# A change to a kernel

A Trainium2 kernel in raw Bass. Each change is traced through the code before it is run; then its result is given, and at the end why.

## The inputs

The reference program's inputs, by name, type and shape:

~~~text
x: float32 [8, 128, 128]
ctx_1024: float32 [8, 128, 128]
mask_BxSxS2_ik1: int32 [8, 128, 128]
L0_attn_w_q: float32 [16, 64, 128]
L0_attn_w_k: float32 [16, 64, 128]
L0_attn_w_v: float32 [16, 64, 128]
L0_attn_w_o: float32 [128, 1024]
L0_xattn_Wq: float32 [128, 128]
L0_xattn_bq: float32 [128]
L0_xattn_Wk: float32 [128, 128]
L0_xattn_bk: float32 [128]
L0_xattn_Wv: float32 [128, 128]
L0_xattn_bv: float32 [128]
L0_xattn_Wo: float32 [128, 128]
L0_xattn_bo: float32 [128]
L0_ffn_router_w: float32 [8, 128]
L0_ffn_w_gate: float32 [8, 256, 128]
L0_ffn_w_up: float32 [8, 256, 128]
L0_ffn_w_down: float32 [8, 128, 256]
~~~

## The kernel

This version passes the check below. Parts that the changes do not touch are left out, as marked.

~~~python
from contextlib import ExitStack
import concourse.bass as bass
from concourse import mybir
F32 = mybir.dt.float32
F32R = mybir.dt.float32r
BF16 = mybir.dt.bfloat16
I32 = mybir.dt.int32
ALU = mybir.AluOpType
ACT = mybir.ActivationFunctionType
AX_X = mybir.AxisListType.X
P = 128
EPS = 1e-5
NEG = -1e30
JITTER2 = 0.02
def head_order(H):
    return [[8 * (g // 2) + g % 2 + 2 * i for i in range(4)] for g in range(H // 4)]
def spread(ap, axis, count):
    wide = ap.unsqueeze(axis)
    shape = list(wide.shape)
    shape[axis] = count
    return wide.broadcast_to(shape)
def build_decoder(nc, x, xT, ctxT, mask, wqT, wkT, wvT, woT, cwqT, cwkT, cwvT, cwoT, cbq, cbk, cbv, cbo,
                  parts, routerT, gateT, upT, down, out):
    B, S, D = x.shape
    H, DQ = 16, 64
    HC, DC = 16, 8
    E = routerT.shape[1]
    F = gateT.shape[1] // E
    NG = H // 4
    FB = F // P
    KB = E * FB
    CH = 256
    NCH = B * S // CH
    TB = CH // P
    WP = E * F // B
    GROUPS = head_order(H)
    ORDER = [("s", 0), ("s", 1), ("s", 2), ("c", 0), ("s", 3), ("c", 1), ("c", 2), ("c", 3)]
    CROSS_ONLY = [("c", j) for j in range(4)]
    AT_X2, AT_LOGITS, AT_CAT, AT_OUT = 1, 2, (3, 6), 7
    AT_K_FIRST = (0, 2)
    AT_X2_LAST, AT_LOGITS_LAST = 0, 0
    FILL = {(B, "ccat"): [0], (B, "out"): [1], (B, "x1"): [2], (B, "q"): [3, 4], (B, 0): [5, 6], (B, 1): [7],
            (B, 2): [8], (B, 3): [9], (B, 4): [10, 11], (B + 1, "ccat"): [12, 13], (B + 1, "out"): [14, 15, 16, 17],
            (B + 1, 0): [18, 19]}
    NFILL = 20
    assert sum(FILL.values(), []) == list(range(NFILL))
    def fill(n, place, work):
        for i in FILL.get((n, place), ()) if isinstance(n, int) else ():
            work(i)
    W_PARTS = [(0, slice(0, 512)), (1, slice(0, 512)), (0, slice(512, 1024)), (1, slice(512, 1024)), (2, slice(0, 1024))]
    W_SCALE = (DQ ** -0.5, 1.0, 1.0)
    WIDE = 10
    assert (S, D, H * DQ, HC * DC) == (P, P, 1024, D)
    with ExitStack() as ctx:
        def sb(name, shape, dt=F32):
            return ctx.enter_context(nc.sbuf_tensor(name, shape, dt))
        def sem(name):
            return ctx.enter_context(nc.semaphore(name))
        x_tok = sb("x_tok", [P, B, D])
        xT_all = sb("xT_all", [P, (B + 2) * S])
        ctxT_all = sb("ctxT_all", [P, (B + 2) * S])
        mask_add = sb("mask_add", [P, B, S], BF16)
        raw = sb("raw", [P, 2 * E * F])
        w_raw = raw[:, 0:3 * H * DQ].rearrange("p (a c) -> p a c", a=3)
        gu_raw = raw[:].rearrange("p (a c) -> p a c", a=2)
        w_hi = sb("w_hi", [P, 3, H * DQ], F32R)
# ... lines 67 to 79 left out
        gu_lo = sb("gu_lo", [P, 2, E * F], F32R)
        down_sb = sb("down_sb", [P, KB, D])
        ident = sb("ident", [P, P])
        causal = sb("causal", [P, P], BF16)
# ... lines 84 to 97 left out
        mv1 = sb("mv1", [P, 4])
        x1 = sb("x1", [P, D])
        ctx_cur = sb("ctx_cur", [P, 2 * S])
        ctx_hi = sb("ctx_hi", [P, 2 * S], F32R)
# ... lines 102 to 118 left out
        rsum_c = sb("rsum_c", [P, HC])
        ccat = sb("ccat", [P, HC, DC])
        ccatT = sb("ccatT", [P, S])
        res2 = sb("res2", [P, D])
# ... lines 123 to 135 left out
        NS = 4
        silu = probs_s[:].rearrange("p a h t -> p (a h t)").rearrange("p (a t) -> p a t", a=NS)
        hid = [raw[:].rearrange("p (k t) -> p k t", k=KB), qkT[:].rearrange("p a k t -> p (a k) t")]
        free_s = probsT_s[:].rearrange("p a h t -> p (a h t)")
        acc = free_s[:, 0:2 * TB * D].rearrange("p (c a d) -> p c a d", c=2, a=TB)
        y_out = free_s[:, 2 * TB * D:3 * TB * D].rearrange("p (a d) -> p a d", a=TB)
        keep1, keep2, hot1, hot2, s2 = [
            probs_c[:].rearrange("p a h t -> p (a h t)")[:, i * B * E:(i + 1) * B * E].rearrange("p (b e) -> p b e", b=B)
            for i in range(5)]
        stat3 = sb("stat3", [P, TB, 6])
        mv3 = sb("mv3", [P, TB, 4])
        bank = [ctx.enter_context(nc.psum_tensor(f"bank{i}", [P, 512], F32)) for i in range(8)]
        SA, SB_, SC, TA, TB_, TC, OS, OC = bank
        SCORES = (SA, SB_, SC)
        TURNED = (TA, TB_, TC)
        def q_bank(do_self):
            return SC if do_self else SB_
        def k_banks(first):
            return (OC, OC) if first else (SC, TC)
        Y_BANK = [TA, TB_, OS]
        def gu_bank(i):
            return (OS, TC, SC)[i % 3] if i < NFILL else (SA, SB_, SC, TC)[i % 4]
        ld_xT, ld_xT_rest, ld_wq, ld_wk, ld_wq_rest, ld_wk_rest, ld_wv, ld_cwqk, ld_x, ld_ctx, ld_mask, ld_wo, ld_cw, ld_gu, ld_down = [
            sem(f"ld_{n}") for n in "xT xT_rest wq wk wq_rest wk_rest wv cwqk x ctx mask wo cw gu down".split()]
        cw_ready = sem("cw_ready")
        stored = sem("stored")
        consts = sem("consts")
        mask_set = sem("mask_set")
        ones_set = sem("ones_set")
        w_hi_done = sem("w_hi_done")
        w_lo_done = sem("w_lo_done")
        gu_split = sem("gu_split")
        (x_split, qk_proj, qk_evac, v_proj, v_evac, rec_s, cat_norm, catT_ps, catT_evac, wo_s, res1_done, stat1_done,
         aggr1_done, var1_done, pow1_done, x1_ready) = [sem(n) for n in (
             "x_split qk_proj qk_evac v_proj v_evac rec_s cat_norm catT_ps catT_evac wo_s res1_done stat1_done "
             "aggr1_done var1_done pow1_done x1_ready").split()]
        scored = {k: sem(f"scored_{k}") for k in "sc"}
        maxed = {k: sem(f"maxed_{k}") for k in "sc"}
        exped = {k: sem(f"exped_{k}") for k in "sc"}
        turned = {k: sem(f"turned_{k}") for k in "sc"}
        turned_evac = {k: sem(f"turned_evac_{k}") for k in "sc"}
        mixed = {k: sem(f"mixed_{k}") for k in "sc"}
        (ctx_ready, ctx_copied, mask_ready, ck_proj, cv_proj, ck_evac, cv_evac, x1T_ps, x1T_evac, cq_proj, cq_evac, k_hi_done,
# ... lines 179 to 181 left out
        (ccatT_ps, ccatT_evac, wo_c, res2_done, stat2_done, aggr2_done, var2_done, pow2_done, x2_ready, x2T_ps,
         x2T_evac, logit_ps, logit_evac, x2_split) = [sem(n) for n in (
             "ccatT_ps ccatT_evac wo_c res2_done stat2_done aggr2_done var2_done pow2_done x2_ready x2T_ps "
             "x2T_evac logit_ps logit_evac x2_split").split()]
        (r_step, r_exp_in, r_exp, dense_ready, w_cur_set, acc_set, gated, silued, gate_done, hid_done, down_ps, combined, chained,
         stat3_done, aggr3_done, var3_done, pow3_done, y_ready) = [sem(n) for n in (
             "r_step r_exp_in r_exp dense_ready w_cur_set acc_set gated silued gate_done hid_done down_ps combined chained "
             "stat3_done aggr3_done var3_done pow3_done y_ready").split()]
        def groups(n, do_self):
            return [(k, g, n if k == "s" else n - 1) for k, g in (ORDER if do_self else CROSS_ONLY)]
        def banks(i, do_self):
            return (SCORES[i % 3], TURNED[i % 3]) if do_self else (SCORES[i % 2], TURNED[i % 2])
        def wait(eng, s, value):
            if not isinstance(value, int) or value > 0:
                eng.wait_ge(s, value)
        def wait_apart(eng, *waits):
            waits = [(s, v if isinstance(v, int) else eng.snap(eng.to_reg(v), min_val=0)) for s, v in waits]
            eng.wait_ge(consts, 2)
            for s, v in waits:
                wait(eng, s, v)
        def slots(eng, slot):
            slot(0, 0, True, False, False)
            slot(1, 1, True, True, False)
            with eng.Fori(1, B // 2) as pair:
                slot(pair * 2, 0, True, True, True)
                slot(pair * 2 + 1, 1, True, True, True)
            slot(B, 0, False, True, True)
            slot(B + 1, 1, False, False, True)
# ... lines 210 to 240 left out
        def _(pool):
            def split_x(n):
                wait_apart(pool, (v_proj, 2 * n), (ld_xT if isinstance(n, int) and n == 0 else ld_xT_rest, 16))
                src = xT_all[:, bass.ds(n * S, 2 * S)]
                pool.tensor_copy(x_hi[:], src).then_inc(x_split, 1)
                wait_apart(pool, (x_split, n + 1))
                pool.tensor_tensor(x_lo[:], src, x_hi[:].bitcast(F32), ALU.subtract).then_inc(x_split, 1)
            def split_ctx(n):
                wait_apart(pool, (ck_proj, n), (ld_ctx, 16))
                src = ctxT_all[:, bass.ds(n * S, 2 * S)]
                pool.tensor_copy(ctx_hi[:], src).then_inc(ctx_ready, 1)
                wait_apart(pool, (ctx_ready, n + 1))
                pool.tensor_tensor(ctx_lo[:], src, ctx_hi[:].bitcast(F32), ALU.subtract).then_inc(ctx_ready, 1)
# ... lines 254 to 262 left out
            pool.affine_select(out=ident[:], in_=ident[:], compare_op=ALU.not_equal, fill=1.0,
                               base=0, pattern=[[-1, P]], channel_multiplier=1)
            pool.affine_select(out=causal[:], in_=causal[:], compare_op=ALU.is_ge, fill=NEG,
                               base=0, pattern=[[-1, P]], channel_multiplier=1).then_inc(consts, 1)
            split_x(0)
# ... lines 268 to 277 left out
            def slot(n, odd, do_self, do_cross, do_post):
                m, l = n - 1, n - 2
                if do_cross:
                    pool.wait_ge(x1_ready, m + 1)
                    wait(pool, res2_done, m)
                    pool.tensor_tensor(x1bo[:], x1[:], cbrow[:, 1, :], ALU.add).then_inc(x1bo_done, 1)
                if do_post:
                    pool.wait_ge(var2_done, l + 1)
                    pool.tensor_tensor(mv2[:, 3:4], mv2[:, 2:3], minus_half[:, 0:1], ALU.pow).then_inc(pow2_done, 1)
                if do_self:
# ... lines 288 to 293 left out
                    if odd:
                        split_x(n + 1)
                        split_ctx(n + 1)
                    else:
                        wait_apart(pool, (cv_proj, n))
                        pool.tensor_copy(ctx_cur[:], ctxT_all[:, bass.ds(n * S, 2 * S)]).then_inc(ctx_copied, 2)
# ... lines 300 to 320 left out
        def _(act):
# ... lines 322 to 328 left out
            def exp(kind, g, n):
                masked, probs, nmax = (masked_s, probs_s, nmax_s) if kind == "s" else (masked_c, probs_c, nmax_c)
                act.wait_ge(maxed[kind], NG * n + g + 1)
                wait(act, turned[kind], NG * n + g - 1)
                for i in range(4):
                    last = act.activation(probs[:, g % 2, i, :], masked[:, g % 2, i, :], ACT.Exp, scale=-1.0,
                                          bias=nmax[:, 4 * g + i:4 * g + i + 1])
                last.then_inc(exped[kind], 1)
            def gate(i):
                act.wait_ge(gated, i + 1)
                wait(act, hid_done, i - NS + 1)
                g = gu_bank(i)[:, 0:CH]
                if i < NFILL:
                    act.activation(silu[:, i % NS, :], g, ACT.Tanh, scale=0.5).then_inc(silued, 1)
                else:
                    act.activation(silu[:, i % NS, :], g, ACT.Silu).then_inc(silued, 1)
            def slot(n, odd, do_self, do_cross, do_post):
                m, l = n - 1, n - 2
                def evac_qk(p):
                    act.wait_ge(qk_proj, 4 * n + p + 1)
                    act.copy(qkT[:, :, p, :], (SA, SB_)[p % 2][:].rearrange("p (a c) -> p a c", a=2)).then_inc(qk_evac, 1)
                def evac_x1T():
                    act.wait_ge(x1T_ps, m + 1)
                    act.copy(x1T[:], TB_[:, 0:S]).then_inc(x1T_evac, 1)
                def round_q():
                    if do_cross:
                        act.wait_ge(cq_evac, m + 1)
                        wait(act, stack_q, m)
                        act.activation(q_hi[:], q_f[:], ACT.Copy, scale=part[:, 0:1]).then_inc(q_hi_done, 1)
                def evac_v(c, b):
                    act.wait_ge(v_proj, 2 * n + c + 1)
                    act.copy(v_sb[:, 8 * c:8 * c + 8, 0:DQ], b[:].rearrange("p (h v) -> p h v", v=DQ)).then_inc(v_evac, 1)
                order = groups(n, do_self)
                live = {"s": do_self, "c": do_cross}
                def at(i):
                    if i < len(order) and live[order[i][0]]:
                        exp(*order[i])
                first = isinstance(n, int) and n == 0
                def evac_k(a):
                    wait(act, stack_k, n)
                    if first:
                        act.wait_ge(ld_cw, 128)
                        act.wait_ge(cw_ready, 3)
                    act.wait_ge(ck_proj, n + a + 1)
                    for c in range(2):
                        s = 2 * a + c
                        last = act.activation(k_f[:, s, :], k_banks(first)[a][:, c * 2 * S:(c + 1) * 2 * S], ACT.Identity,
                                              bias=cb[:, 1, s:s + 1])
                    last.then_inc(ck_evac, 1)
                def round_k():
                    act.wait_ge(ck_evac, n + 2)
                    act.activation(k_hi[:], k_f[:], ACT.Copy, scale=part[:, 1:2]).then_inc(k_hi_done, 2)
                if do_self and not odd:
                    evac_qk(0)
                    evac_qk(1)
                    if not first:
                        evac_k(0)
                    evac_qk(2)
                    if not first:
# ... lines 388 to 394 left out
                    evac_qk(7)
                    at(0)
                elif do_cross and odd:
                    at(0)
                    evac_x1T()
                elif do_cross:
                    fill(n, "ccat", gate)
                    fill(n, "out", gate)
                    evac_x1T()
                    fill(n, "x1", gate)
                    round_q()
                    fill(n, "q", gate)
                    at(0)
                elif do_self and odd:
                    at(0)
                if not do_cross and do_post:
                    fill(n, "ccat", gate)
                    fill(n, "out", gate)
                if do_self:
                    wait(act, mixed["s"], NG * n)
                    if first:
                        act.wait_ge(ones_set, 1)
                    evac_v(0, OS)
                    at(1)
                    if odd:
                        round_q()
                    evac_v(1, TC)
                if do_self and not odd and not first:
                    round_k()
                def evac_turned_c(i):
                    if i in range(len(order)) and order[i][0] == "c" and do_cross:
                        g = order[i][1]
                        act.wait_ge(turned["c"], NG * m + g + 1)
                        wait(act, mixed["c"], NG * m + g - 1)
                        act.copy(probsT_c[:, g % 2].rearrange("p h t -> p (h t)"),
                                 banks(i, do_self)[1][:]).then_inc(turned_evac["c"], 1)
                for i in range(len(order) + 1):
                    if do_self:
                        if i >= 2:
                            at(i)
                        evac_turned_c(i - 1)
                    else:
                        at(i + 1)
                        evac_turned_c(i)
                    if i == (AT_X2 + 1 if do_self else AT_X2_LAST) and do_post:
                        act.wait_ge(x2T_ps, l + 1)
                        act.copy(x2T_cur[:], OC[:, 0:S]).then_inc(x2T_evac, 1)
                    if first and i in AT_K_FIRST:
                        evac_k(AT_K_FIRST.index(i))
                        if i == AT_K_FIRST[1]:
                            round_k()
                    fill(n, i, gate)
            slots(act, slot)
            for i in range(NFILL, 2 * KB):
                gate(i)
                if i == NFILL + 11:
                    act.wait_ge(r_exp_in, 1)
                    act.activation(r_a[:, 4:6].rearrange("p a b e -> p (a b e)"),
                                   r_a[:, 0:2].rearrange("p a b e -> p (a b e)"), ACT.Exp).then_inc(r_exp, 1)
            for i in range(2 * KB, NCH * KB):
                gate(i)
        @block.vector
        def _(dve):
            dve.memset(v_sb[:], 1.0)
            dve.memset(cv[:], 1.0).then_inc(ones_set, 1)
            dve.wait_ge(ones_set, 1)
            for done, (i, cols) in enumerate(W_PARTS):
                dve.wait_ge(w_hi_done, done + 1)
                dve.scalar_tensor_tensor(out=w_lo[:, i, cols], in0=w_raw[:, i, cols], scalar=W_SCALE[i],
                                         in1=w_hi[:, i, cols].bitcast(F32), op0=ALU.mult,
                                         op1=ALU.subtract).then_inc(w_lo_done, 1)
            def group_max(kind, g, n, b):
                masked, nmax, add = (masked_s, nmax_s, causal) if kind == "s" else (masked_c, nmax_c, mask_cur)
                waits = [(scored[kind], NG * n + g + 1), (exped[kind], NG * n + g - 1)]
                if kind == "c" and g == 0:
                    waits.append((mask_ready, n + 1))
                wait_apart(dve, *waits)
                for i in range(4):
                    last = dve.tensor_tensor_reduce(
                        out=masked[:, g % 2, i, :], in0=b[:, i * S:(i + 1) * S], in1=add[:], scale=-1.0,
                        scalar=3e38, op0=ALU.add, op1=ALU.min, accum_out=nmax[:, 4 * g + i:4 * g + i + 1])
                last.then_inc(maxed[kind], 1)
            def evac_turned(kind, g, n, b):
                if kind == "c":
                    return
                dve.wait_ge(turned["s"], NG * n + g + 1)
                wait(dve, mixed["s"], NG * n + g - 1)
                dve.tensor_copy(probsT_s[:, g % 2].rearrange("p h t -> p (h t)"), b[:]).then_inc(turned_evac["s"], 1)
            def normalise_s(g, n):
                o = OS[:, 0:4 * (DQ + 1)].rearrange("p (h v) -> p h v", h=4)
                dve.wait_ge(mixed["s"], NG * n + g + 1)
                r = rsum_s[:, 4 * g:4 * g + 4]
                dve.reciprocal(r, o[:, :, DQ]).then_inc(rec_s, 1)
                dve.wait_ge(rec_s, NG * n + g + 1)
                dve.tensor_tensor(cat[:, g], o[:, :, 0:DQ], spread(r, 2, DQ),
                                  ALU.mult).then_inc(cat_norm, 1)
            def evac_catT(a, n):
                dve.wait_ge(catT_ps, 2 * n + a + 1)
                dve.tensor_copy(catT[:, 4 * a:4 * a + 4, :].rearrange("p c t -> p (c t)"), TC[:]).then_inc(catT_evac, 1)
            def statistics(res, stat, mv, sems, n):
                res_done, stat_done, aggr_done, var_done = sems
                dve.wait_ge(res_done, n + 1)
                dve.bn_stats(stat, res).then_inc(stat_done, 1)
                wait_apart(dve, (stat_done, n + 1))
                dve.bn_aggr(mv[:, 0:2], stat).then_inc(aggr_done, 1)
                dve.wait_ge(aggr_done, n + 1)
                dve.tensor_scalar(mv[:, 2:3], mv[:, 1:2], EPS, None, ALU.add).then_inc(var_done, 1)
            def hidden(i):
                c, k = i // KB, i % KB
                dve.wait_ge(silued, i + 1)
                wait(dve, down_ps, (c - 2) * E + k // FB + 1 if c >= 2 else 0)
                b, t = gu_bank(i), silu[:, i % NS, :]
                if i < NFILL:
                    dve.scalar_tensor_tensor(out=t, in0=t, scalar=1.0, in1=b[:, 0:CH], op0=ALU.add,
                                             op1=ALU.mult).then_inc(gate_done, 1)
                    dve.wait_ge(gate_done, i + 1)
                    dve.scalar_tensor_tensor(out=hid[c % 2][:, k, :], in0=t, scalar=0.5, in1=b[:, CH:2 * CH],
                                             op0=ALU.mult, op1=ALU.mult).then_inc(hid_done, 1)
                else:
                    dve.tensor_tensor(hid[c % 2][:, k, :], t, b[:, CH:2 * CH], ALU.mult).then_inc(hid_done, 1)
            def slot(n, odd, do_self, do_cross, do_post):
                m, l = n - 1, n - 2
                order = groups(n, do_self)
                live = {"s": do_self, "c": do_cross}
                def at(i, f):
                    if 0 <= i < len(order) and live[order[i][0]]:
                        f(*order[i], banks(i, do_self)[f is evac_turned])
                def normalise_x2():
                    dve.wait_ge(pow2_done, l + 1)
                    dve.tensor_scalar(x2_cur[:], res2[:], mv2[:, 0:1], mv2[:, 3:4], ALU.subtract,
                                      ALU.mult).then_inc(x2_ready, 1)
                def stack_of_q():
                    dve.wait_ge(q_hi_done, m + 1)
                    wait(dve, scored["c"], NG * m)
                    dve.scalar_tensor_tensor(out=q_stack[:], in0=q_f[:], scalar=part[:, 2:3], in1=q_hi[:].bitcast(F32),
                                             op0=ALU.mult, op1=ALU.add).then_inc(stack_q, 1)
                if odd:
                    at(0, group_max)
                if do_post:
                    dve.wait_ge(ccatT_ps, l + 1)
                    dve.tensor_copy(ccatT[:], TB_[:, 0:S]).then_inc(ccatT_evac, 1)
                    fill(n, "ccat", hidden)
                if odd:
                    at(1, group_max)
                if do_post:
                    dve.wait_ge(wo_c, l + 1)
                    dve.wait_ge(x1bo_done, l + 1)
                    dve.tensor_tensor(res2[:], OC[:, 0:D], x1bo[:], ALU.add).then_inc(res2_done, 1)
                    statistics(res2[:], stat2[:], mv2, (res2_done, stat2_done, aggr2_done, var2_done), l)
                    fill(n, "out", hidden)
                if do_cross:
                    if not do_post:
                        dve.wait_ge(cw_ready, 4)
                    dve.wait_ge(cq_proj, m + 1)
                    dve.tensor_tensor(q_f[:], q_bank(do_self)[:].rearrange("p (s t) -> p s t", s=4), spread(cbq_sb[:], 2, S),
                                      ALU.add).then_inc(cq_evac, 1)
                fill(n, "x1", hidden)
                if do_cross and odd:
                    dve.wait_ge(cv_proj, m + 2)
                    dve.wait_ge(ld_cw, 128)
                    wait(dve, mixed["c"], NG * m)
                    for a in range(2):
                        last = dve.tensor_tensor(cv[:, a * HC:(a + 1) * HC, 0:DC],
                                                 TB_[:, a * D:(a + 1) * D].rearrange("p (h v) -> p h v", v=DC),
                                                 cbrow[:, 0, :].rearrange("p (h v) -> p h v", v=DC), ALU.add)
                    last.then_inc(cv_evac, 2)
                if do_self and not odd:
                    at(0, group_max)
                    at(1, group_max)
                if do_cross:
                    stack_of_q()
                if not do_self:
                    normalise_x2()
                if not do_self:
                    at(0, group_max)
                    at(1, group_max)
                fill(n, "q", hidden)
                for i in range(len(order) + 1):
                    at(i, evac_turned)
                    at(i + 2, group_max)
                    if i == AT_X2 - 1 and do_post and do_self:
                        normalise_x2()
                    if i >= 1 and order[i - 1][0] == "s" and do_self:
                        normalise_s(order[i - 1][1], n)
                    if i in AT_CAT and do_self:
                        evac_catT(AT_CAT.index(i), n)
                    if i < len(order):
                        fill(n, i, hidden)
                    if i == (AT_LOGITS if do_self else AT_LOGITS_LAST) and do_post:
                        dve.wait_ge(logit_ps, l + 1)
                        dve.tensor_copy(logits[:, bass.ds(l, 1), :].rearrange("p a e -> p (a e)"),
                                        OC[:, 0:E]).then_inc(logit_evac, 1)
                if do_self and not odd:
                    dve.wait_ge(k_hi_done, n + 2)
                    wait(dve, scored["c"], NG * n)
                    dve.scalar_tensor_tensor(out=k_stack[:], in0=k_f[:], scalar=part[:, 3:4], in1=k_hi[:].bitcast(F32),
                                             op0=ALU.mult, op1=ALU.add).then_inc(stack_k, 2)
                if do_self:
                    dve.wait_ge(wo_s, n + 1)
                    dve.wait_ge(ld_x, 16)
                    dve.tensor_tensor(res1[:], OS[:, 0:D], x_tok[:, bass.ds(n, 1), :].rearrange("p a d -> p (a d)"),
                                      ALU.add).then_inc(res1_done, 1)
                    statistics(res1[:], stat1[:], mv1, (res1_done, stat1_done, aggr1_done, var1_done), n)
                if do_cross:
                    o = OC[:, 0:HC * (DC + 1)].rearrange("p (h v) -> p h v", h=HC)
                    dve.wait_ge(mixed["c"], NG * m + NG)
                    dve.reciprocal(rsum_c[:], o[:, :, DC]).then_inc(rec_c, 1)
                    dve.wait_ge(rec_c, m + 1)
                    dve.tensor_tensor(ccat[:], o[:, :, 0:DC], spread(rsum_c[:], 2, DC),
                                      ALU.mult).then_inc(ccat_norm, 1)
                fill(n, len(order), hidden)
                if do_self:
                    dve.wait_ge(pow1_done, n + 1)
                    wait(dve, x1T_ps, n)
                    wait(dve, x1bo_done, n)
                    dve.tensor_scalar(x1[:], res1[:], mv1[:, 0:1], mv1[:, 3:4], ALU.subtract,
                                      ALU.mult).then_inc(x1_ready, 1)
            slots(dve, slot)
            steps = [0]
            def step(ins):
                steps[0] += 1
                ins.then_inc(r_step, 1)
                two, third = (steps[0] - 1) // 3, (steps[0] - 1) % 3
                if third < 2 and NFILL + 2 * two + third < 2 * KB:
                    hidden(NFILL + 2 * two + third)
                dve.wait_ge(r_step, steps[0])
            s = logits[:]
            m1, i1, z1, z2 = (r_m[:, i, :] for i in range(4))
            d1, d2, t, u, e1, e2 = (r_a[:, i] for i in range(6))
            def wide(v):
                return spread(v, 2, E)
            tt = dve.tensor_tensor
            dve.wait_ge(logit_evac, B)
            def one_hot(dst, scores, top):
                step(tt(dst, scores, wide(top), ALU.is_equal))
                step(tt(dst, dst, pos[:], ALU.mult))
                step(dve.tensor_reduce(i1, dst, AX_X, ALU.min))
                step(tt(dst, pos[:], wide(i1), ALU.is_equal))
            def far(dst, diff, top):
                step(dve.scalar_tensor_tensor(out=dst, in0=s, scalar=-1.0, in1=s, op0=ALU.mult, op1=ALU.max))
                step(tt(dst, dst, wide(top), ALU.max))
                step(dve.scalar_tensor_tensor(out=dst, in0=dst, scalar=-JITTER2, in1=diff, op0=ALU.mult,
                                              op1=ALU.is_le))
            step(dve.tensor_reduce(m1, s, AX_X, ALU.max))
            step(tt(d1, s, wide(m1), ALU.subtract))
            one_hot(hot1[:], s, m1)
            far(keep1[:], d1, m1)
            step(dve.scalar_tensor_tensor(out=s2[:], in0=hot1[:], scalar=NEG, in1=s, op0=ALU.mult, op1=ALU.add))
            step(dve.tensor_reduce(z1, s2[:], AX_X, ALU.max))
            step(tt(d2, s, wide(z1), ALU.subtract))
            far(keep2[:], d2, z1)
# ... lines 646 to 658 left out
            def combine(c, e):
# ... lines 660 to 663 left out
                for tb in range(TB):
                    b = c * TB + tb
                    if e == 0:
                        wait(dve, y_ready, b - 2 * TB + 1)
                    else:
                        dve.wait_ge(combined, (ce - 1) * TB + tb + 1)
                    dve.scalar_tensor_tensor(out=acc[:, c % 2, tb, :], in0=Y_BANK[ce % 3][:, tb * P:(tb + 1) * P],
                                             scalar=dense_w[:, b, e:e + 1],
                                             in1=x2_all[:, b, :] if e == 0 else acc[:, c % 2, tb, :],
                                             op0=ALU.mult, op1=ALU.add).then_inc(combined, 1)
            def statistics_of_y(c, tb):
                b = c * TB + tb
                dve.wait_ge(combined, (c * E + E - 1) * TB + tb + 1)
                dve.bn_stats(stat3[:, tb, :], acc[:, c % 2, tb, :]).then_inc(stat3_done, 1)
                dve.wait_ge(stat3_done, b + 1)
                dve.bn_aggr(mv3[:, tb, 0:2], stat3[:, tb, :]).then_inc(aggr3_done, 1)
                dve.wait_ge(aggr3_done, b + 1)
                dve.tensor_scalar(mv3[:, tb, 2:3], mv3[:, tb, 1:2], EPS, None, ALU.add).then_inc(var3_done, 1)
            def normalise_y(c, tb):
                b = c * TB + tb
                dve.wait_ge(pow3_done, b + 1)
                wait(dve, stored, 16 * TB * c)
                dve.tensor_scalar(y_out[:, tb, :], acc[:, c % 2, tb, :], mv3[:, tb, 0:1], mv3[:, tb, 3:4],
                                  ALU.subtract, ALU.mult).then_inc(y_ready, 1)
            for c in range(NCH + 1):
                for e in range(E if c < NCH else 3):
                    if c + e:
                        if e == 0:
                            combine(c - 1, E - 1)
                        elif c < NCH:
                            combine(c, e - 1)
                    if c + 2 < NCH:
                        for fb in range(FB):
                            hidden((c + 2) * KB + e * FB + fb)
                    if c and e == 1:
                        for tb in range(TB):
                            statistics_of_y(c - 1, tb)
                    if c and e == 2:
                        for tb in range(TB):
                            normalise_y(c - 1, tb)
        @block.tensor
        def _(pe):
            def split_product(dst, w, xs, start=True):
                (wh, wl), (xh, xl) = w, xs
                pe.matmul(dst, wh, xh, start=start, stop=False)
                pe.matmul(dst, wh, xl, start=False, stop=False)
                return pe.matmul(dst, wl, xh, start=False, stop=True)
            def gate_up(i):
                c, k = i // KB, i % KB
                b = gu_bank(i)
                if k == 0:
                    pe.wait_ge(x2_split, 2 * TB * (c + 1))
                    if c == 0:
                        pe.wait_ge(gu_split, 2 * B)
                wait(pe, hid_done, i - 2 if i < NFILL else i - 3)
                toks = slice(c * CH, (c + 1) * CH)
                cols = slice(k * P, (k + 1) * P)
                for a in range(2):
                    last = split_product(b[:, a * CH:(a + 1) * CH], (gu_hi[:, a, cols], gu_lo[:, a, cols]),
                                         (x2T_hi[:, toks], x2T_lo[:, toks]))
                last.then_inc(gated, 1)
            def keep_warm(times):
                for _ in range(times):
                    pe.matmul(OC[:], x_hi[:, 0:S], w_hi[:, 2, 0:512], start=True, stop=True)
            def score_s(g, n, half, b):
                if not half and g < 2:
                    pe.wait_ge(qk_evac, 4 * n + 7 + g)
                for i, h in enumerate(GROUPS[g]):
                    rows, toks = slice(64 * (h % 2), 64 * (h % 2) + 64), slice(half * S, (half + 1) * S)
                    last = pe.matmul(b[:, i * S:(i + 1) * S], qkT[rows, 0, h // 2, toks], qkT[rows, 1, h // 2, toks],
                                     start=True, stop=True)
                last.then_inc(scored["s"], 1)
            def score_c(j, m, half, b):
                if j == 0:
                    pe.wait_ge(stack_q, m + 1)
                    pe.wait_ge(stack_k, m + 2 - half)
                rows = slice(32 * j, 32 * j + 32)
                for i in range(4):
                    last = pe.matmul(b[:, i * S:(i + 1) * S], q_stack[rows, i, :],
                                     k_stack[rows, i, half * S:(half + 1) * S], start=True, stop=True)
                last.then_inc(scored["c"], 1)
            def turn(kind, g, n, b):
                probs = probs_s if kind == "s" else probs_c
                pe.wait_ge(exped[kind], NG * n + g + 1)
                for i in range(4):
                    last = pe.transpose(b[:, i * S:(i + 1) * S], probs[:, g % 2, i, :], ident[:])
                last.then_inc(turned[kind], 1)
            def mix_s(g, n):
                pe.wait_ge(turned_evac["s"], NG * n + g + 1)
                if g == 0:
                    pe.wait_ge(v_evac, 2 * n + 2)
                else:
                    pe.wait_ge(cat_norm, NG * n + g)
                for i, h in enumerate(GROUPS[g]):
                    last = pe.matmul(OS[:, i * (DQ + 1):(i + 1) * (DQ + 1)], probsT_s[:, g % 2, i, :], v_sb[:, h, :],
                                     start=True, stop=True)
                last.then_inc(mixed["s"], 1)
            def mix_c(j, m, half):
                pe.wait_ge(turned_evac["c"], NG * m + j + 1)
                for i in range(4):
                    h = 4 * j + i
                    last = pe.matmul(OC[:, h * (DC + 1):(h + WIDE) * (DC + 1)], probsT_c[:, j % 2, i, :],
                                     cv[:, half * HC + h:half * HC + h + WIDE, :].rearrange("p h v -> p (h v)"),
                                     start=True, stop=True)
                last.then_inc(mixed["c"], 1)
            def turn_cat(a, n):
                pe.wait_ge(cat_norm, NG * n + 2 * a + 2)
                for i in range(4):
                    g, half = 2 * a + i // 2, i % 2
                    last = pe.transpose(TC[:, i * P:(i + 1) * P],
                                        cat[:, g, 2 * half:2 * half + 2, :].rearrange("p h v -> p (h v)"), ident[:])
                last.then_inc(catT_ps, 1)
            def slot(n, odd, do_self, do_cross, do_post):
                m, l = n - 1, n - 2
                first = isinstance(n, int) and n == 0
                def project_qk(p):
                    b = (SA, SB_)[p % 2]
                    if p == 0:
                        pe.wait_ge(x_split, n + 2)
                        if first:
                            pe.wait_ge(consts, 2)
                    if first and p in (0, 4):
                        pe.wait_ge(w_lo_done, 2 if p == 0 else 4)
                    if p >= 2:
                        pe.wait_ge(qk_evac, 4 * n + p - 1)
                    cols = slice(p * P, (p + 1) * P)
                    for a in range(2):
                        last = split_product(b[:, a * 2 * S:(a + 1) * 2 * S], (w_hi[:, a, cols], w_lo[:, a, cols]),
                                             (x_hi[:], x_lo[:]))
                    last.then_inc(qk_proj, 1)
                def project_v(c):
                    b = (OS, TC)[c]
                    if first:
                        pe.wait_ge(w_lo_done, 5)
                    if c == 0:
                        wait(pe, res1_done, n)
                    elif not odd and not first:
                        pe.wait_ge(ck_evac, n + 2)
                    cols, toks = slice(c * 512, (c + 1) * 512), slice(odd * S, (odd + 1) * S)
                    pe.matmul(b[:], x_hi[:, toks], w_hi[:, 2, cols], start=True, stop=False)
                    pe.matmul(b[:], x_hi[:, toks], w_lo[:, 2, cols], start=False, stop=False)
                    pe.matmul(b[:], x_lo[:, toks], w_hi[:, 2, cols], start=False, stop=True).then_inc(v_proj, 1)
                def turn_ccat():
                    pe.wait_ge(ccat_norm, l + 1)
                    pe.transpose(TB_[:, 0:S], ccat[:].rearrange("p h v -> p (h v)"), ident[:]).then_inc(ccatT_ps, 1)
                def project_out_c():
                    pe.wait_ge(ccatT_evac, l + 1)
                    pe.matmul(OC[:, 0:D], ccatT[:], cwo_sb[:], start=True, stop=True).then_inc(wo_c, 1)
                def turn_x1():
                    pe.wait_ge(x1_ready, m + 1)
                    if do_post:
                        pe.wait_ge(ccatT_evac, l + 1)
                    pe.transpose(TB_[:, 0:S], x1[:], ident[:]).then_inc(x1T_ps, 1)
                def turn_x2():
                    pe.wait_ge(x2_ready, l + 1)
                    pe.transpose(OC[:, 0:S], x2_cur[:], ident[:]).then_inc(x2T_ps, 1)
                def project_kc(a):
                    b = k_banks(first)[a]
                    if first and a:
                        pe.wait_ge(ck_evac, 1)
                    pe.wait_ge(ctx_ready, n + 2)
                    if first:
                        pe.wait_ge(cw_ready, 2)
                    for c in range(2):
                        s = 2 * a + c
                        last = split_product(b[:, c * 2 * S:(c + 1) * 2 * S], (cwk_hi[:, s, :], cwk_lo[:, s, :]),
                                             (ctx_hi[:], ctx_lo[:]))
                    last.then_inc(ck_proj, 1)
                def project_vc():
                    pe.wait_ge(x1T_evac, m + 1)
                    pe.wait_ge(ctx_copied, m + 2)
                    for a in range(2):
                        last = pe.matmul(TB_[:, a * D:(a + 1) * D], ctx_cur[:, a * S:(a + 1) * S], cwv_sb[:], start=True,
                                         stop=True)
                    last.then_inc(cv_proj, 2)
                def project_qc():
                    pe.wait_ge(x1T_evac, m + 1)
                    if do_self and not odd:
                        pe.wait_ge(ck_evac, n + 1)
                    for s in range(4):
                        last = pe.matmul(q_bank(do_self)[:, s * S:(s + 1) * S], cwq_sb[:, s, :], x1T[:], start=True, stop=True)
                    last.then_inc(cq_proj, 1)
                order = groups(n, do_self)
                live = {"s": do_self, "c": do_cross}
                def score(i):
                    if i < len(order):
                        kind, g, row = order[i]
                        if i == (2 if do_self else 1) and do_cross:
                            pe.wait_ge(cq_evac, m + 1)
                        if do_cross and not do_self and i >= 2:
                            pe.wait_ge(maxed["c"], NG * m + i - 1)
                        if live[kind]:
                            (score_s if kind == "s" else score_c)(g, row, odd if kind == "s" else 1 - odd,
                                                                  banks(i, do_self)[0])
                if not odd:
                    if do_self:
                        project_qk(0)
                        project_qk(1)
                        if not first:
                            project_kc(0)
                    if do_post:
                        turn_ccat()
                        fill(n, "ccat", gate_up)
                    if do_self:
                        project_qk(2)
                        if not first:
                            project_kc(1)
                    if do_post:
                        project_out_c()
                        fill(n, "out", gate_up)
                    if do_self:
                        project_qk(3)
                    if do_cross:
                        turn_x1()
                        fill(n, "x1", gate_up)
                    if do_self:
                        project_qk(4)
                    if do_cross:
                        project_qc()
                        fill(n, "q", gate_up)
                    if do_self:
                        project_qk(5)
# ... lines 886 to 889 left out
                    if do_self:
                        project_v(0)
                        project_v(1)
                else:
                    score(0)
                    score(1)
                    if do_post:
                        turn_ccat()
                        fill(n, "ccat", gate_up)
                    if do_self:
                        project_v(0)
                    if do_post:
                        project_out_c()
                        fill(n, "out", gate_up)
                    if do_cross:
                        turn_x1()
# ... lines 906 to 910 left out
                for i in range(len(order) + 1):
# ... lines 912 to 927 left out
                    if i >= 1 and live[order[i - 1][0]]:
# ... lines 929 to 931 left out
                        if kind == "s":
                            mix_s(g, row)
                        else:
                            mix_c(g, row, 1 - odd)
                    if i in AT_CAT and do_self:
                        turn_cat(AT_CAT.index(i), n)
                    if i == (AT_X2 if do_self else AT_X2_LAST) and do_post:
                        turn_x2()
                    fill(n, i, gate_up)
                    if i == (AT_LOGITS if do_self else AT_LOGITS_LAST) and do_post:
                        pe.wait_ge(x2T_evac, l + 1)
                        pe.matmul(OC[:, 0:E], x2T_cur[:], router_sb[:], start=True, stop=True).then_inc(logit_ps, 1)
                    if i == AT_OUT and do_self:
# ... lines 945 to 947 left out
                        for k in range(2 * NG):
                            last = pe.matmul(OS[:, 0:D], catT[:, k, :], wo_sb[:, k, :], start=(k == 0),
                                             stop=(k == 2 * NG - 1))
                        last.then_inc(wo_s, 1)
            slots(pe, slot)
            def down_product(c, e):
                ce = c * E + e
                pe.wait_ge(hid_done, (ce + 1) * FB)
                wait(pe, combined, TB * (ce - 2))
                for tb in range(TB):
                    for fb in range(FB):
                        last = pe.matmul(Y_BANK[ce % 3][:, tb * P:(tb + 1) * P],
                                         hid[c % 2][:, e * FB + fb, tb * P:(tb + 1) * P], down_sb[:, e * FB + fb, :],
                                         start=(fb == 0), stop=(fb == FB - 1))
                last.then_inc(down_ps, 1)
# ... lines 963 to 971 left out
def kernel(**inputs):
# ... lines 973 to 976 left out
    B, S, D = a["x"].shape
    w_o = a["L0_attn_w_o"]
    H, DQ, _ = a["L0_attn_w_q"].shape
    E, F, _ = a["L0_ffn_w_gate"].shape
# ... lines 981 to 1012 left out
    args = [nc.dram_tensor(f"in_{k}", v.shape, mybir.dt.from_np(v.dtype), kind="ExternalInput").ap()
            for k, v in laid.items()]
    out = nc.dram_tensor("out_0", (B, S, D), F32, kind="ExternalOutput").ap()
# ... lines 1016 to 1019 left out
~~~

## The check

Each version is built for the chip and then run in the instruction-level simulator with its race detector on. The run must end, and the outputs must be finite and agree with the reference within bounds. A version can fail by a data race, a semaphore race, a deadlock, NaN or inf, wrong values, a read of memory that it has not written, or a refusal by the build. The simulator fills memory that was never written with NaN and refuses most reads of bytes that still belong to an earlier tile.

## Change 1, to the kernel above

~~~diff
--- before.py
+++ after.py
@@ -39,10 +39,10 @@
     AT_X2, AT_LOGITS, AT_CAT, AT_OUT = 1, 2, (3, 6), 7
     AT_K_FIRST = (0, 2)
     AT_X2_LAST, AT_LOGITS_LAST = 0, 0
-    FILL = {(B, "ccat"): [0], (B, "out"): [1], (B, "x1"): [2], (B, "q"): [3, 4], (B, 0): [5, 6], (B, 1): [7],
-            (B, 2): [8], (B, 3): [9], (B, 4): [10, 11], (B + 1, "ccat"): [12, 13], (B + 1, "out"): [14, 15, 16, 17],
-            (B + 1, 0): [18, 19]}
-    NFILL = 20
+    FILL = {(B, "start"): [0, 1], (B, "ccat"): [2], (B, "out"): [3], (B, "x1"): [4], (B, "q"): [5], (B, 0): [6, 7],
+            (B, 1): [8], (B, 2): [9], (B, 3): [10], (B, 4): [11, 12, 13], (B + 1, "ccat"): [14],
+            (B + 1, "out"): [15, 16, 17, 18], (B + 1, 0): [19, 20]}
+    NFILL = 21
     assert sum(FILL.values(), []) == list(range(NFILL))
     def fill(n, place, work):
         for i in FILL.get((n, place), ()) if isinstance(n, int) else ():
@@ -154,7 +154,7 @@
             return (OC, OC) if first else (SC, TC)
         Y_BANK = [TA, TB_, OS]
         def gu_bank(i):
-            return (OS, TC, SC)[i % 3] if i < NFILL else (SA, SB_, SC, TC)[i % 4]
+            return (TC, SC, OS)[i % 3] if i < NFILL else (SA, SB_, SC, TC)[i % 4]
         ld_xT, ld_xT_rest, ld_wq, ld_wk, ld_wq_rest, ld_wk_rest, ld_wv, ld_cwqk, ld_x, ld_ctx, ld_mask, ld_wo, ld_cw, ld_gu, ld_down = [
             sem(f"ld_{n}") for n in "xT xT_rest wq wk wq_rest wk_rest wv cwqk x ctx mask wo cw gu down".split()]
         cw_ready = sem("cw_ready")
@@ -363,6 +363,7 @@
                 def at(i):
                     if i < len(order) and live[order[i][0]]:
                         exp(*order[i])
+                fill(n, "start", gate)
                 first = isinstance(n, int) and n == 0
                 def evac_k(a):
                     wait(act, stack_k, n)
@@ -528,6 +529,7 @@
                     wait(dve, scored["c"], NG * m)
                     dve.scalar_tensor_tensor(out=q_stack[:], in0=q_f[:], scalar=part[:, 2:3], in1=q_hi[:].bitcast(F32),
                                              op0=ALU.mult, op1=ALU.add).then_inc(stack_q, 1)
+                fill(n, "start", hidden)
                 if odd:
                     at(0, group_max)
                 if do_post:
@@ -570,8 +572,8 @@
                     at(1, group_max)
                 fill(n, "q", hidden)
                 for i in range(len(order) + 1):
+                    at(i + 2, group_max)
                     at(i, evac_turned)
-                    at(i + 2, group_max)
                     if i == AT_X2 - 1 and do_post and do_self:
                         normalise_x2()
                     if i >= 1 and order[i - 1][0] == "s" and do_self:
@@ -711,11 +713,13 @@
             def gate_up(i):
                 c, k = i // KB, i % KB
                 b = gu_bank(i)
+                if i == 2:
+                    pe.wait_ge(res1_done, B)
                 if k == 0:
                     pe.wait_ge(x2_split, 2 * TB * (c + 1))
                     if c == 0:
                         pe.wait_ge(gu_split, 2 * B)
-                wait(pe, hid_done, i - 2 if i < NFILL else i - 3)
+                wait(pe, hid_done, max([j + 1 for j in range(i) if gu_bank(j) is b], default=0))
                 toks = slice(c * CH, (c + 1) * CH)
                 cols = slice(k * P, (k + 1) * P)
                 for a in range(2):
@@ -855,6 +859,7 @@
                         if live[kind]:
                             (score_s if kind == "s" else score_c)(g, row, odd if kind == "s" else 1 - odd,
                                                                   banks(i, do_self)[0])
+                fill(n, "start", gate_up)
                 if not odd:
                     if do_self:
                         project_qk(0)
~~~

### Trace

1. The diff, hunk by hunk.
 - FILL gains (B, "start"): [0, 1] and is re-dealt. NFILL goes from 20 to 21.
 - gu_bank below NFILL becomes (TC, SC, OS)[i % 3].
 - ACT, DVE and PE each get a fill(n, "start", ...) at the top of slot.
 - DVE's slot loop puts at(i + 2, group_max) before at(i, evac_turned), in every slot.
 - gate_up gains a res1_done >= B wait at i == 2. Its hid_done wait is now computed from the last earlier user of the same bank.

2. Sizes. qkT is viewed as hid[1] with rows "(a k)" and holds 2 * 8 = 16 rows of 256 columns, so KB <= 16. w_raw takes 3 * 1024 columns of raw's 2 * E * F, so E * F >= 1536 and KB >= 12. Step 8 fixes KB. The FILL lists concatenate as 0,1 | 2 | 3 | 4 | 5 | 6,7 | 8 | 9 | 10 | 11,12,13 | 14 | 15..18 | 19,20, which is range(21). The assert holds.

3. Are TC and SC free at the start of slot B? In slot B-1, TC is last written by turn_cat at i = 6 and read by evac_catT. The output projection at i = 7 reads catT; its wait is in left-out lines 945-947, unchanged. SC is last written by score(5), c1, and read by group_max. Exp c1 waits on maxed, and PE's turn waits on exped, so PE has passed that read. Slot B's scores use SA and SB_, its turns TA and TB_, and project_qc SB_. Both banks are free. OS first comes at i = 2, and `pe.wait_ge(res1_done, B)` orders it behind DVE's res1 read.

4. Do the "start" fills lock up? PE gate_up(0) and (1) find no earlier bank user, so the hid_done wait is absent. They need x2_split >= 4 (samples 0 and 1, long past) and gu_split >= 2B. The printed pool slot B soon waits for res2_done B-1, which comes only after project_out_c. The old gate_up(0) stood ahead of that too, so the splits cannot depend on it. ACT gate(0), gate(1) and DVE hidden(0), hidden(1) follow in the same order, and turn_ccat needs only an old ccat_norm. silu overlays probs_s, whose last turns precede gate_up(0) in PE order, and `gated` orders ACT behind them. It flows.

5. Middle and last fills.
 - gate_up(3) on TC waits 1; 4 on SC waits 2; 5 on OS waits 3; 6 and 7 wait 4 and 5.
 - At i = 4 of slot B, 11, 12 and 13 wait 9, 10 and 11. DVE has done hidden(0..10) by its i = 3.
 - In slot B+1, 14 waits 12; 15..18 wait 13..16; 19 and 20 wait 17 and 18.
 - ACT's order of gates matches, including "ccat" and "out" under `not do_cross and do_post`.
 These waits are all met.

6. After NFILL the banks are (SA, SB_, SC, TC)[i % 4]. i = 21 takes SB_ and i = 24 takes SA, with no earlier gate user, hence no wait. Their last readers were slot B's group_max of c3 and c2, which the PE turns already cover. i = 22 takes SC after j = 19 and waits 20. i = 25 waits 22, which also covers OS from j = 20 before a later down_product, if the left-out PE tail issues gates first. From i = 25 on, the wait is i - 3 as before.

7. Does the DVE swap close a cycle? group_max(i + 2) needs the score at i + 2 and an exp two groups back of its kind.
 - i = 2: group_max of s3 needs exp s1, at position 1.
 - i = 4: c2 needs exp c0, at position 3.
 - i = 5: c3 needs exp c1, at position 5; DVE's evac of position 5 is a plain return for kind "c".
 - PE's mix of position i comes only in its iteration i + 1, so evac_turned(i) can be later.
 Lines 912-927, which hold score and turn, are left out; no cycle shows in the printed part. On the data side, mix_s waits turned_evac explicitly and masked reuse is guarded by exped. Nothing found.

8. Who else uses NFILL? ACT's tail reads `for i in range(NFILL, 2 * KB): gate(i)` with `if i == NFILL + 11:` guarding `act.wait_ge(r_exp_in, 1)` and the Exp into r_a[:, 4:6] with `.then_inc(r_exp, 1)`. With NFILL = 20 the test is i == 31, which is met only when 2 * KB >= 32. With KB <= 16 from step 2, KB is 16 and the range is 20..31, so the Exp sat on the last trip. This assumes the passing version issues that Exp, as its purpose demands.
 Now the range is 21..31 and the test is i == 32. First trip 21, a middle trip 26, last trip 31: none matches. The following loop `range(2 * KB, NCH * KB)` starts at 32 but only calls gate(i). The Exp and the only printed increment of r_exp are therefore never issued.

9. Is that increment needed? The router on DVE names `d1, d2, t, u, e1, e2` as r_a rows 0..5, so e1 and e2 are exactly what the missing Exp would write. r_exp exists for this hand-over between ACT and DVE. The consuming lines 646-658 are left out; for ACT's output to be read safely across engines, DVE must wait there on r_exp >= 1. With no increment, that wait never ends. DVE then never produces dense_w or runs combine; PE stalls on `combined`, and y_ready never comes. The DVE step() fills are sound: hidden(21..31) needs 11 places, one fewer than before.

10. Weighing. The start fills, bank rotation, recomputed waits and swap close on the printed lines. The constant offset NFILL + 11 falls one past the end of its loop, which is certain on every schedule because it is decided while the Python unrolls. Had DVE lacked the wait, unwritten e1 and e2 would be read instead, but a dedicated semaphore makes the wait far likelier. The forecast is a hang: DVE waiting on r_exp at 0.

Verdict before the run: it deadlocks (chance of passing: 3 in 100).

### Result

The version deadlocked.

~~~text
DeadlockException: Deadlock detected!
simulate(): machine quiescent with 46 timeline(s) still parked — deadlock:
  core 0 I-1872: parked on SemWait { wait: SyncWait { sync_type: semaphore, id: 185, ant_name: Some("r_exp"), wait_mode: sem_ge_imm, wait_value: Some(1), wait_reg: None }, receive_overhead_ns: 7 }
  core 0 I-3399: parked on SemWait { wait: SyncWait { sync_type: semaphore, id: 192, ant_name: Some("hid_done"), wait_mode: sem_ge_imm, wait_value: Some(33), wait_reg: None }, receive_overhead_ns: 29 }
[cut]
~~~

## Trying a fix

Step 8 found it: `NFILL + 11` is now 32, outside ACT's `range(NFILL, 2 * KB)`. I-1872 waits for `r_exp` at 1, which the unissued Exp should supply. The other shown wait, `hid_done` at 33, is downstream. The message is cut. Anchoring to `2 * KB - 1` restores the Exp.

~~~diff
--- before.py
+++ after.py
@@ -449,5 +449,5 @@
             for i in range(NFILL, 2 * KB):
                 gate(i)
-                if i == NFILL + 11:
+                if i == 2 * KB - 1:
                     act.wait_ge(r_exp_in, 1)
                     act.activation(r_a[:, 4:6].rearrange("p a b e -> p (a b e)"),
~~~

The Exp follows `gate(31)`, its former place, and supplies `r_exp`. `gate(31)` needs `hid_done` 28, reached by `hidden(27)` at router step 10, while the printed steps run to 15 before the left-out lines, so no cycle appears. Risk remains in the hidden tail: the first reuse of OS by a down product, and the chunk loop, which did not finish in the failed run. The printed waits cover them, so a pass is likely. Chance of passing: 88 in 100.

The patched version passed the check.

The pass confirms the cause and the patch cures the fault, giving up no part of change 1. It was not run on a chip. The printed waits put `hidden(27)` before `gate(31)`. The increment of `r_exp_in`, on which the restored Exp waits, is in left-out lines. "The printed waits cover them" is a guess, as the order of PE's tail is left out.

## Why change 1 failed

The deciding rule comes from the code: a wait whose increment is absent from the program cannot end, whatever the schedule. Before change 1 the test agreed with the loop only because the sum of the two constants fell on the last trip. The Trainium skill's page "Debugging Trainium Hangs" lists unsatisfiable semaphore waits as a cause of hangs. A chip would hang too, though that was not run.

The trace in hindsight. The forecast was right, and step 8 decided it. One consequence in step 9 is likely false: "PE stalls on `combined`". `gate_up(36)` writes SA, last used by gate 32, and so waits for `hid_done` at 33. ACT's `gate(36)` asks for the same count, but only after `gated` reaches 37, which `gate_up(36)` cannot supply while `hid_done` is 32. PE is therefore likely parked on `hid_done`.

Step 9 guessed the DVE wait from left-out lines; the message confirms that something waits for `r_exp` at 1. Step 4 leaned on the old order for the splits, and steps 3, 6 and 7 touched left-out PE lines. The patched version passed with only the Exp test changed, which settles those doubts for the simulator.

To carry over. When a fill count such as `NFILL` changes, recompute every loop bound and equality test built on it, and check that each one-off instruction carrying a semaphore increment is still emitted on some trip.
